# A change to a kernel

A Trainium2 kernel in raw Bass. Each change is traced through the code before it is run; then its result is given, and at the end why.

## The inputs

From the reference program:

~~~python
kernel_name = 'mk_conv_attn_hybrid_d2_conv_nhwc256_r2_813df9'
~~~

The reference program's inputs, by name, type and shape:

~~~text
x: float32 [2, 32, 32, 128]
L0_conv_qkv_w: float32 [128, 384]
L0_conv_qkv_b: float32 [384]
L0_conv_rpb: float32 [8, 13, 13]
L0_conv_proj_w: float32 [128, 128]
L0_conv_proj_b: float32 [128]
L0_conv_g1_w: float32 [128, 32]
L0_conv_g1_b: float32 [32]
L0_conv_g2_w: float32 [32, 1]
L0_conv_g2_b: float32 [1]
L0_conv_ln_g: float32 [128]
L0_conv_ln_b: float32 [128]
L1_attn_Wt: float32 [128, 32]
L1_attn_Wx: float32 [128, 32]
L1_attn_bh: float32 [32]
L1_attn_Wa: float32 [32, 1]
L1_attn_ba: float32 [1]
L1_ffn_gate_w: float32 [128, 8]
L1_ffn_gate_b: float32 [8]
L1_ffn_w1: float32 [8, 128, 512]
L1_ffn_b1: float32 [8, 512]
L1_ffn_w2: float32 [8, 512, 128]
L1_ffn_b2: float32 [8, 128]
~~~

## The kernel

This version passes the check below. Parts that the changes do not touch are left out, as marked.

~~~python
from contextlib import ExitStack
import numpy as np
import concourse.bass as bass
from concourse import mybir
F32 = mybir.dt.float32
I32 = mybir.dt.int32
U32 = mybir.dt.uint32
ALU = mybir.AluOpType
ACT = mybir.ActivationFunctionType
AX = mybir.AxisListType.X
P = 128
B, HT, WD, C = 2, 32, 32, 128
NT = B * HT * WD
L = HT * WD
ROWS = P // WD
NB = NT // P
# ... lines 17 to 21 left out
NG = 4
TOP, INNER, BOTTOM = range(3)
KEY_ROWS = (ROWS + HALO, ROWS + 2 * HALO, ROWS + HALO)
HW = WD // 2
HQ = P // 2
KW_COLS = HW + HALO
STRIP = HT * KW_COLS
KEYS = tuple(rows * KW_COLS for rows in KEY_ROWS)
KMAX = KEYS[INNER]
# ... lines 31 to 37 left out
RS = 16
BS = RS // 2
# ... lines 40 to 42 left out
QPG = P // U
# ... lines 44 to 53 left out
HL = L // 2
# ... lines 55 to 58 left out
_COLS = [("wqe", C), ("wqo", C), ("wk", C), ("wv", C), ("g1w", GH), ("bqe", 1), ("bqo", 1), ("bk", 1), ("bg1", 1),
         ("g2w", NG), ("g2b", 1), ("bv", C), ("ident", P),
         ("proj", 2 * C), ("sel", NG),
         ("lng", C), ("lnb", C), ("wt", U), ("wx4", P), ("wa", 2 * U), ("gate", NE), ("gateb", NE),
# ... lines 63 to 81 left out
    n, half = divmod(k, 2)
    row, rows = (0, 1) if n == 0 else (HT - 1, 1) if n == BPI else (ROWS * n - HALO, ROWS + 2)
# ... lines 84 to 104 left out
def rsqrt_estimate(nc, link, y, half, w):
    link(nc.vector.tensor_scalar(w.bitcast(I32), half.bitcast(I32), 1, None, ALU.arith_shift_right))
    link(nc.vector.tensor_scalar(y.bitcast(I32), w.bitcast(I32), -1.0, float(0x5F3759DF - (1 << 22) - (1 << 31)),
                                 ALU.mult, ALU.add))
# ... lines 109 to 115 left out
def rsqrt_one(nc, link, y, half, w):
    link(nc.vector.tensor_scalar(w.bitcast(I32), half.bitcast(I32), 1, None, ALU.arith_shift_right))
    link(nc.vector.tensor_scalar(y.bitcast(I32), w.bitcast(I32), -1.0, float(0x5F3759DF - (1 << 22) - (1 << 31)), ALU.mult, ALU.add))
# ... lines 119 to 121 left out
BEGIN = dict(zip(range(RS, NR), [2, 4] + [6 + 3 * k for k in range(12)] + [42, 44]))
# ... lines 123 to 128 left out
        self.block, self.half, self.first, self.units = block, half, first, units
        self.last = first + units - 1
# ... lines 131 to 171 left out
def round_at(t, step):
    return next((rho for rho in range(RS, NR) if step(rho) == t), None)
def block_at(t, step):
    return next((j for j in range(BS, NB) if step(j) == t), None)
def turn_at(t):
    return next(((rho, c) for rho in range(RS, NR) for c in range(CHUNKS)
# ... lines 178 to 184 left out
def turn_uses(t):
    n = sum(r < t for r in ROWS_STEPS)
    n += sum(turn_step(rho, c) < t for rho in range(RS, NR) for c in range(CHUNKS))
    return n + sum(phase_step(p, 2 + half) < t for p in range(NB) for half in range(2))
def sixth_writes(t):
    n = sum(values_step(rho) < t for rho in range(RS, NR))
    return n + sum(phase_step(p, 5) < t for p in range(NB))
def sixth_reads(t):
    n = sum(values_step(2 * j + 1) < t for j in range(BS, NB))
    return n + sum(phase_step(p, 5) < t for p in range(NB))
def misc_uses(t):
    n = sum((sums_step(j) < t) + (spread_step(j) < t) + (project_step(j) < t) for j in range(BS, NB))
    return n + sum(phase_step(p, k) < t for p in range(NB) for k in (8, 9, 10))
def program(nc, cst_d, xT_d, x_d, top_d, inner_d, bottom_d, w1_d, w2_d, b2_d, count_d, xbuf_d, out_d):
    with ExitStack() as ctx:
# ... lines 200 to 204 left out
        def c_(name, lo=0, hi=None):
            a, b = CST[name]
            return cst[:, a + lo:(a + hi if hi is not None else b)]
        xT = sb("xT", [P, 2 * B * STRIP])
# ... lines 209 to 220 left out
        def key_columns(frm, half):
            return bank(frm).rearrange("p (r w) -> p r w", w=WD)[:, :, first_col(half):first_col(half) + KW_COLS]
# ... lines 223 to 239 left out
        size = max(btab_cols + 3 * NG * KMAX + 2 * CHUNKS * NG * P, 2 * NE * FF + TILES * C + 2 * PLACED * P)
# ... lines 241 to 245 left out
        prob = [back[:, o + i * NG * KMAX:o + (i + 1) * NG * KMAX].rearrange("p (g k) -> p g k", g=NG)
                for i in range(3)]
        o += 3 * NG * KMAX
        pts = [back[:, o + i * CHUNKS * NG * P:o + (i + 1) * CHUNKS * NG * P].rearrange("p (c k) -> p c k", c=CHUNKS)
# ... lines 250 to 260 left out
        ots = [sb(f"ots{i}", [P, 2 * P]) for i in range(2)]
        otn = [sb(f"otn{i}", [P, 2 * P]) for i in range(2)]
        mn = [sb(f"mn{i}", [P, NG]) for i in range(3)]
# ... lines 264 to 267 left out
        k4 = sb("k4", [P, NT])
# ... lines 269 to 301 left out
        ps = ctx.enter_context(nc.psum_tensor("ps", [P, 8 * 512], F32))
        def bank(i, lo=0, hi=512):
            return ps[:, 512 * i + lo:512 * i + hi]
# ... lines 305 to 310 left out
        q_ready, k_ready, v_ready, g1_ready = sem("q_ready"), sem("k_ready"), sem("v_ready"), sem("g1_ready")
        gz_done, gt_ready = sem("gz_done"), sem("gt_ready")
        s_done, n_ready, p_ready, pt_done = sem("s_done"), sem("n_ready"), sem("p_ready"), sem("pt_done")
        ptd_ready, pta_ready, pv_done = sem("ptd_ready"), sem("pta_ready"), sem("pv_done")
        ots_ready, z_done, rz_ready, zt_done = sem("ots_ready"), sem("z_done"), sem("rz_ready"), sem("zt_done")
        otn_ready, proj_done, y_ready = sem("otn_ready"), sem("proj_done"), sem("y_ready")
# ... lines 317 to 320 left out
        ln_scale, ln_rows, ln_last = sem("ln_scale"), sem("ln_rows"), sem("ln_last")
        t_ready = [sem(f"t_ready{i}") for i in range(4)]
        tT_done, tT_ready = sem("tT_done"), sem("tT_ready")
        k4_done, k4_ready, q4_done, q4_ready = sem("k4_done"), sem("k4_ready"), sem("q4_done"), sem("q4_ready")
# ... lines 325 to 340 left out
        rows_8, rows_12, rows_14, rows_15 = (project_step(j) + 1 for j in (11, 13, 14, 15))
        SCALES = (0, 0, rows_8 + 1, rows_12, rows_14, rows_15, rows_15 + 2)
# ... lines 343 to 369 left out
        def _(sp):
            sp.dma_start(cst[:, 0:CST_FIRST], cst_d[:, 0:CST_FIRST]).then_inc(ld_cst, 16)
            def load_strips(i):
                img, lo = i // 2 * 2 * STRIP, i % 2 * STRIP // 2
                to, frm = (t[:, img:img + 2 * STRIP].rearrange("p (s k) -> p s k", s=2)[:, :, lo:lo + STRIP // 2]
                           for t in (xT, xT_d))
                sp.dma_start(to, frm).then_inc(ld_xT[i], 16)
# ... lines 377 to 400 left out
            def fetch(to, lo, hi, c0, c1, done):
                src = xbuf_d[lo * P:hi * P, c0:c1].rearrange("(n p) c -> p n c", p=P)
                sp.dma_start(to[:, lo:hi, :], src).then_inc(done, 16)
# ... lines 404 to 417 left out
        def _(pool):
# ... lines 419 to 426 left out
            def turns(lo, hi):
                y, half, w = lny[:, lo:hi], lnh[:, lo:hi], lnw[:, lo:hi]
                for _ in range(3):
                    chain(nc.gpsimd.tensor_tensor(w, y, half, ALU.mult))
                    chain(nc.gpsimd.tensor_tensor(w, w, y, ALU.mult))
                    chain(nc.gpsimd.tensor_scalar(w, w, -1.5, 1.0, ALU.add, ALU.mult))
                    chain(nc.gpsimd.tensor_tensor(y, w, y, ALU.mult))
                chain.end()
            def scale_rows(n, lo, hi, plain=False):
                pool.wait_ge(ln_scale, n)
                if plain:
                    turns(lo, hi)
                for j in range(lo, hi):
                    last = nc.gpsimd.tensor_scalar(y_all[:, j, :], y_all[:, j, :], mvs[:, j, 0:1], lny[:, j:j + 1],
                                                   ALU.subtract, ALU.mult)
                chain(last)
                chain.end()
            def weigh_rows(name, op, lo, hi, done=False):
                rows = y_all[:, lo:hi, :]
                last = nc.gpsimd.tensor_tensor(rows, rows, c_(name)[:, None, :].broadcast_to([P, hi - lo, C]), op)
                if done:
                    last.then_inc(ln_rows, 1)
                else:
                    chain(last)
                    chain.end()
            def normal_rows(n, lo, hi, plain=False):
                pool.wait_ge(ln_last, n)
                if plain:
                    turns(lo, hi)
                for j in range(lo, hi):
                    last = nc.gpsimd.tensor_scalar(x_all[:, j, :], y_all[:, j, :], mvs[:, j, 0:1], lny[:, j:j + 1],
# ... lines 458 to 468 stand in the diff
                img = GROUPS[GROUP_AT[u]].block // BPI
                if u >= DEPTH:
                    pool.wait_ge(h_used, u - DEPTH + 1)
                if u in KEYS_NEEDED:
                    pool.wait_ge(k4_ready, KEYS_NEEDED[u])
                    pool.wait_ge(q4_ready, KEYS_NEEDED[u])
                for n, (at, k0, keys, m, _, _) in enumerate(tiles_of_unit(u)):
                    lo, hi = pool_part(u, n)
                    if lo < hi and n < own_tiles(u):
                        last = nc.gpsimd.tensor_scalar(ring[u % DEPTH][:, at + lo:at + hi],
                                                       k4[:, img * L + k0 + lo:img * L + k0 + hi], q4[:, m:m + 1],
                                                       1.0, ALU.add, ALU.mult)
# ... lines 481 to 486 left out
            def scatter(i):
# ... lines 488 to 491 left out
                    pool.wait_ge(xn_ready, NB)
                    pool.wait_ge(ld_xe[0], 16)
                nc.gpsimd.indirect_dma_start(xbuf_d, bass.IndirectOffsetOnAxis(ap=slots[i % 2][:, :], axis=0),
                                             rec[i % 2][:, :], None, bounds_check=NE * CAP - 1,
# ... lines 496 to 502 stand in the diff
                if p is not None:
                    scatter(p)
                for u in sums_at(t):
                    key_query_sums(u)
                p = query_block(t, 6)
# ... lines 508 to 535 stand in the diff
                pool.wait_ge(prb_ready, min(q, 2) + 1)
                for k in range(5 * q, 5 * q + 5):
                    last = nc.gpsimd.tensor_scalar(b2w[:, k, :], b2w[:, k, :], prb[:, k:k + 1], 1.0, ALU.mult, ALU.mult)
                last.then_inc(b2w_ready, 1)
            def send(k):
# ... lines 541 to 556 left out
        def _(pe):
# ... lines 558 to 561 left out
            def own_tokens(i, half):
                at = i // 2 * 2 * STRIP + half * STRIP + i % 2 * STRIP // 2
                off = half * HW - first_col(half)
                return xT[:, at:at + STRIP // 2].rearrange("p (r w) -> p r w", w=KW_COLS)[:, :, off:off + HW]
            def query_key_rows(w, i, to, done):
                for half in range(2):
                    out = (bank(to).rearrange("p (r w) -> p r w", w=WD)[:, :, half * HW:(half + 1) * HW] if w == "wk" else
                           bank(to, half * 256, (half + 1) * 256).rearrange("p (r w) -> p r w", w=HW))
                    last = nc.tensor.matmul(out, c_(w), own_tokens(i, half), start=True, stop=True)
                last.then_inc(done, 1)
# ... lines 572 to 576 left out
            def value_rows(group, to):
                img, first = group // VGROUPS, group % VGROUPS * 4
                for n in range(min(4, VB - first)):
                    row, rows, half = value_window(first + n)
                    at = (2 * img + half) * STRIP + row * KW_COLS
                    last = nc.tensor.matmul(bank(to, n * C, (n + 1) * C)[0:rows * KW_COLS, :],
                                            xT[:, at:at + rows * KW_COLS], c_("wv"), start=True, stop=True)
                return last
            def gate_rows(to):
                for i in range(4):
                    pe.wait_ge(ld_xT[i], 16)
                    for half in range(2):
                        out = bank(to)[i * GH:(i + 1) * GH, :].rearrange("p (r w) -> p r w", w=WD)
                        last = nc.tensor.matmul(out[:, :, half * HW:(half + 1) * HW], c_("g1w"), own_tokens(i, half),
                                                start=True, stop=True)
                last.then_inc(g1_done, 1)
            def gate_sums(to):
                pe.wait_ge(g1_ready, 1)
                for k in range(4):
                    last = nc.tensor.matmul(bank(to, k * NG, (k + 1) * NG), g1[:, k * P:(k + 1) * P], c_("g2w"),
                                            start=True, stop=True)
                last.then_inc(gz_done, 1)
            def score(rho, g, to):
                j, r = divmod(rho, 2)
                img, at = divmod(j, BPI)
                n = KEYS[kind_of(j)]
                dims = slice(g * HP, (g + 1) * HP)
                for half in range(2):
                    q0 = at // 4 * 512 + half * 256 + at % 4 * HQ
                    k0 = half * STRIP + first_row(j) * KW_COLS
                    last = nc.tensor.matmul(bank(to, 0, n)[half * HQ:(half + 1) * HQ, :],
                                            q_par[r][dims, q0:q0 + HQ], kT[dims, k0:k0 + n], start=True, stop=True)
                return last
            def scores(rho):
# ... lines 611 to 618 stand in the diff
                    last = score(rho, g, 2 + g % 2)
                last.then_inc(pair_done, 1)
            def turn_chunk(rho, c, to):
                lo, hi = chunk_keys(rho // 2, c)
                for g in range(NG):
                    last = nc.tensor.transpose(bank(to, g * P, (g + 1) * P)[0:hi - lo, :], prob[rho % 3][:, g, lo:hi],
                                               c_("ident"))
                return last
            def turn_probs(rho, c):
                j, r = divmod(rho, 2)
                if c == 0:
                    pe.wait_ge(p_ready, NG * (rho + 1))
# ... lines 631 to 633 left out
            def turn_probs_late(rho, c):
                if c == 0:
                    pe.wait_ge(p_ready, NG * (rho + 1))
# ... lines 637 to 639 left out
            def value_products(rho):
                j, r = divmod(rho, 2)
                out = bank(6, r * P, (r + 1) * P).rearrange("p (r w) -> p r w", w=WD)
                for half in range(2):
                    for c in range(CHUNKS):
                        lo, hi = chunk_keys(j, c)
                        for g in range(NG):
                            at = g * P + half * HQ
                            last = nc.tensor.matmul(out[g * HP:(g + 1) * HP, :, half * HW:(half + 1) * HW],
                                                    vals[0:hi - lo, value_block(j, c, half), 2 * g + r, :],
                                                    pts[r][0:hi - lo, c, at:at + HQ].rearrange("p (r w) -> p r w", w=HW),
                                                    start=(c == 0), stop=(c == CHUNKS - 1))
                return last
            def values(rho):
                pe.wait_ge(ptd_ready, rho + 1)
                pe.wait_ge(pta_ready, rho + 1)
                if rho < RPI:
                    pe.wait_ge(v_ready, values_needed(rho // 2))
                if rho % 2 == 0 and rho:
                    pe.wait_ge(ots_ready, rho // 2)
                value_products(rho).then_inc(pv_done, 1)
            def values_late(t, rho):
                if rho == RS:
                    pe.wait_ge(ots_ready, BS)
# ... lines 664 to 668 left out
            def head_sums(j):
                for r in range(2):
                    last = nc.tensor.matmul(bank(7, r * NG, (r + 1) * NG), ots[j % 2][:, r * P:(r + 1) * P],
                                            c_("sel"), start=True, stop=True)
                return last
            def sums(j):
                pe.wait_ge(ots_ready, j + 1)
                if j:
                    pe.wait_ge(y_ready, j)
                    if 2 * j + 1 in VALUES_AT:
                        pe.wait_ge(v_ready, 4 + VALUES_AT.index(2 * j + 1))
                else:
                    pe.wait_ge(ld_rest, 16)
                    pe.wait_ge(gt_ready, 1)
                head_sums(j).then_inc(z_done, 1)
# ... lines 684 to 688 left out
            def sums_late(t, j):
                pe.wait_ge(sixth_read, sixth_reads(values_step(2 * j + 1)) + 1)
                if j == BS:
                    pe.wait_ge(y_ready, BS)
# ... lines 693 to 710 left out
                return last
            def project(j):
                pe.wait_ge(otn_ready, j + 1)
                project_heads(j).then_inc(proj_done, 1)
            def project_late(t, j):
# ... lines 716 to 722 stand in the diff
            def key_half(half, to):
                pe.wait_ge(tT_ready, half + 1)
                nc.tensor.matmul(bank(to), c_("wx4"), xT[:, half * 512:(half + 1) * 512],
                                 start=True, stop=True).then_inc(k4_done, 1)
            def query_columns(half, to):
                pe.wait_ge(tT_ready, half + 1)
                by4 = xT[:, half * HL:(half + 1) * HL].rearrange("p (m g) -> p g m", g=QPG)
                for g in range(QPG):
                    last = nc.tensor.matmul(bank(to, 0, P)[g * U:(g + 1) * U, :], c_("wt"), by4[:, g, :],
                                            start=True, stop=True)
                last.then_inc(q4_done, 1)
# ... lines 734 to 743 left out
            pe.wait_ge(pads_ready, 1)
            for rho in range(RS):
                if rho + 1 < RS:
                    scores(rho + 1)
                if rho >= 3 and rho % 2:
# ... lines 749 to 754 stand in the diff
                turn_probs(rho, 1)
                if rho == RS - 2:
                    pe.wait_ge(n_ready, NG * (RS - 1) + 1)
                    turn_tokens(0, 0)
                if rho >= 2 and rho % 2 == 0:
                    spread((rho - 2) // 2)
                if rho == 0:
                    pe.wait_ge(v_ready, 2)
                    gate_rows(7)
                if rho == 1:
                    gate_sums(7)
# ... lines 766 to 775 stand in the diff
            pe.wait_ge(pta_ready, RS)
            query_key_rows("wqo", 2, 4, q_done)
            project(BS - 1)
            pe.wait_ge(ptd_ready, RS)
            query_key_rows("wk", 2, 5, k_done)
            def energies(t, half):
# ... lines 782 to 790 left out
                for at, _, keys, _, row, c in (tiles if keys_whole(t) else tiles[half * QPG:(half + 1) * QPG]):
                    to, at = (half, at + half * HL) if keys_whole(t) else (n % 2, at)
                    last = nc.tensor.matmul(bank(to)[c * U:(c + 1) * U, :],
# ... lines 794 to 807 left out
            def turn_main(p, half):
# ... lines 809 to 814 left out
                to = 5 if p == NB - 1 and half else 4
                for k in range(4):
                    last = nc.tensor.transpose(bank(to, k * P, (k + 1) * P),
                                               pm[:, (4 * half + k) * P:(4 * half + k + 1) * P], c_("ident"))
                last.then_inc(turn_done if to == 4 else last_turned, 1)
# ... lines 820 to 846 left out
            def keep_clock(n, to):
                for _ in range(n):
                    nc.tensor.matmul(bank(to, 0, P), c_("ident"), c_("tri"), start=True, stop=True)
# ... lines 850 to 854 left out
            for t in range(END):
                if t == 1:
                    keep_clock(16, 6)
                if t == KEYS_1 + 1:
                    pe.wait_ge(q_ready, 6)
                    turn_tokens(1, 3)
                    pe.wait_ge(k4_ready, 1)
                    query_columns(1, 2)
                    pe.wait_ge(k_ready, 3)
                    key_half(1, 5)
# ... lines 865 to 880 left out
                if t == ENTRY:
                    pe.wait_ge(n_ready, NG * (RPI + 3))
                    query_key_rows("wqe", 3, 2, q_done)
                    query_key_rows("wqo", 3, 3, q_done)
                if t == ENTRY + 3:
                    pe.wait_ge(n_ready, NG * (RPI + 4))
# ... lines 887 to 900 left out
                if t == TOKENS_2:
                    pe.wait_ge(n_ready, NG * NR)
                    turn_tokens(2, 3)
                if t == KEYS_2:
                    key_half(2, 2)
                    query_columns(2, 3)
# ... lines 907 to 909 left out
                if t == rows_15 + 4:
                    query_columns(3, 3)
                if t == rows_15 + 5:
                    pe.wait_ge(q4_ready, 4)
                    key_half(3, 3)
# ... lines 915 to 989 left out
        def _(act):
            act.wait_ge(small_ready, 1)
            def query_rows(img, i, r, frm):
                act.wait_ge(q_done, 4 * img + 2 * i + r + 1)
                nc.scalar.activation(q_par[r][:, i * 512:(i + 1) * 512], bank(frm), ACT.Identity,
                                     bias=sbq[:, r:r + 1], scale=SCALE).then_inc(q_ready, 1)
            def soften(rho, gs):
                j, r = divmod(rho, 2)
                n = KEYS[kind_of(j)]
                for g in gs:
                    act.wait_ge(n_ready, NG * rho + g + 1)
                    p = prob[rho % 3][:, g, 0:n]
                    nc.scalar.activation(p, p, ACT.Exp, bias=mn[rho % 3][:, g:g + 1],
                                         scale=-1.0).then_inc(p_ready, 1)
            def turned(rho):
                act.wait_ge(pt_done, CHUNKS * rho + 1)
                if rho >= 2:
                    act.wait_ge(pv_done, rho - 1)
                n = chunk_keys(rho // 2, 0)[1]
                nc.scalar.activation(pts[rho % 2][0:n, 0, :], bank(4)[0:n, :], ACT.Copy).then_inc(pta_ready, 1)
            def heads_out(j):
                act.wait_ge(pv_done, 2 * j + 2)
                if j >= 2:
                    act.wait_ge(otn_ready, j - 1)
                nc.scalar.activation(ots[j % 2][:, :], bank(6, 0, 2 * P), ACT.Copy).then_inc(ots_ready, 1)
            def tokens_out(half, frm):
                act.wait_ge(tT_done, half + 1)
                nc.scalar.activation(xT[:, half * 512:(half + 1) * 512], bank(frm), ACT.Copy).then_inc(tT_ready, 1)
            def keys_out(half, frm):
                act.wait_ge(k4_done, half + 1)
                nc.scalar.activation(k4[:, half * 512:(half + 1) * 512], bank(frm), ACT.Copy).then_inc(k4_ready, 1)
# ... lines 1021 to 1023 left out
            soften(0, range(NG))
            for rho in range(RS):
                if rho >= 2 and rho % 2 == 0:
                    heads_out((rho - 2) // 2)
                if rho + 1 < RS:
                    soften(rho + 1, (0, 1))
                turned(rho)
                if rho + 1 < RS:
                    soften(rho + 1, (2, 3))
                if rho == RS - 2:
                    tokens_out(0, 0)
                if rho == 0:
                    act.wait_ge(g1_done, 1)
                    nc.scalar.activation(g1, bank(7), ACT.Relu, bias=c_("bg1")).then_inc(g1_ready, 1)
                if rho == 1:
                    act.wait_ge(gz_done, 1)
                    nc.scalar.activation(gt[:, :].rearrange("p (g k) -> p k g", g=NG),
                                         bank(7, 0, NB).rearrange("p (k g) -> p k g", g=NG), ACT.Tanh,
# ... lines 1042 to 1048 stand in the diff
                    known = 1 if t < NEW_KEYS[1] else 2
                    act.wait_ge(k4_ready, known)
                    act.wait_ge(q4_ready, known)
                    if t >= DEPTH:
                        act.wait_ge(h_used, t - DEPTH + 1)
                    for at, k0, keys, m, _, _ in tiles[own:]:
                        last = nc.scalar.activation(ring[t % DEPTH][:, at:at + keys], k4[:, k0:k0 + keys], ACT.Tanh,
                                                    bias=q4[:, m:m + 1])
                if own:
                    to = tiles[own][0] if own < len(tiles) else QPG * L
# ... lines 1059 to 1066 left out
                    last = nc.scalar.activation(ring[t % DEPTH][:, 0:to], ring[t % DEPTH][:, 0:to], ACT.Tanh)
# ... lines 1068 to 1136 left out
        def _(dve):
# ... lines 1138 to 1143 left out
            def key_rows(i, frm):
                dve.wait_ge(k_done, i + 1)
                for half in range(2):
                    last = nc.vector.tensor_scalar(key_strip(half, i % 2), key_columns(frm, half), c_("bk"), None, ALU.add)
                last.then_inc(k_ready, 1)
            def query_rows(i, r, frm):
                dve.wait_ge(q_done, 2 * i + r + 1)
                at = i % 2 * 512
                nc.vector.tensor_scalar(q_par[r][:, at:at + 512], bank(frm), SCALE, sbq[:, r:r + 1], ALU.mult,
                                        ALU.add).then_inc(q_ready, 1)
            def value_rows(group, frm):
# ... lines 1155 to 1157 left out
                if first == 0:
                    nc.vector.tensor_tensor(vals[0:KW_COLS, 0:2, :, 0:HD],
                                            bank(frm, 0, 2 * C)[0:KW_COLS, :].rearrange("p (n h d) -> p n h d", n=2, h=NH),
                                            c_("bv").rearrange("p (h d) -> p h d", h=NH)[0:KW_COLS, None, :, :].broadcast_to(
                                                [KW_COLS, 2, NH, HD]), ALU.add)
                    first, n = 2, 2
                lo = first % 4
                return nc.vector.tensor_tensor(vals[0:keys, first:first + n, :, 0:HD],
                                               bank(frm, lo * C, (lo + n) * C)[0:keys, :].rearrange(
                                                   "p (n h d) -> p n h d", n=n, h=NH),
                                               c_("bv").rearrange("p (h d) -> p h d", h=NH)[0:keys, None, :, :].broadcast_to(
                                                   [keys, n, NH, HD]), ALU.add).then_inc(v_ready, 1)
            def bias_score(rho, g, frm):
                j, r = divmod(rho, 2)
                kind = kind_of(j)
                n = KEYS[kind]
                if g == 0 and 3 <= rho < RS + 3:
                    dve.wait_ge(pt_done, CHUNKS * (rho - 2))
                if g == 0 and rho >= RS + 3:
                    dve.wait_ge(turn_done, probs_before(rho - 3, CHUNKS - 1) + 1)
                nc.vector.tensor_tensor_reduce(out=prob[rho % 3][:, g, 0:n], in0=bank(frm, 0, n),
                                               in1=btab[kind][:, 2 * g + r, :], scale=-1.0, scalar=3e38,
# ... lines 1180 to 1187 stand in the diff
                for g in range(2 * pair, 2 * pair + 2):
                    bias_score(rho, g, 2 + g % 2)
            def turned(rho):
                dve.wait_ge(pt_done, CHUNKS * rho + 2)
                if rho >= 2:
                    dve.wait_ge(pv_done, rho - 1)
                lo, hi = chunk_keys(rho // 2, 1)
                nc.vector.tensor_copy(pts[rho % 2][0:hi - lo, 1, :], bank(5)[0:hi - lo, :]).then_inc(ptd_ready, 1)
            def turned_late(rho, c):
                dve.wait_ge(turn_done, probs_before(rho, c) + 1)
                if rho < RS + 2:
                    dve.wait_ge(pv_done, rho - 1)
# ... lines 1200 to 1220 left out
            def scale_heads(j):
                return nc.vector.tensor_tensor(otn[j % 2][:, :], ots[j % 2][:, :], bank(7, P, 3 * P), ALU.mult)
            def scaled(j):
                dve.wait_ge(zt_done, j + 1)
                dve.wait_ge(ots_ready, j + 1)
                if j >= 2:
                    dve.wait_ge(proj_done, j - 1)
                scale_heads(j).then_inc(otn_ready, 1)
# ... lines 1229 to 1231 left out
            def gate_heads(j):
                return nc.vector.scalar_tensor_tensor(y_all[:, j, :], bank(7, 3 * P, 4 * P), gate[:, j:j + 1], x_all[:, j, :],
                                                      ALU.mult, ALU.add)
            def gated(j):
                dve.wait_ge(proj_done, j + 1)
                gate_heads(j).then_inc(y_ready, 1)
# ... lines 1238 to 1240 left out
            def heads_out_late(t, j):
                dve.wait_ge(sixth_done, sixth_writes(t + 1))
                nc.vector.tensor_copy(ots[j % 2][:, :], bank(6, 0, 2 * P)).then_inc(sixth_read, 1)
            def row_stats(lo, hi):
                for j in range(lo, hi):
                    last = nc.vector.bn_stats(bns[:, j, :], y_all[:, j, :])
                link(last)
                for j in range(lo, hi):
                    last = nc.vector.bn_aggr(mvs[:, j, :], bns[:, j, :])
                link(last)
                link.end()
            def scale(lo, hi, half, w):
                a = slice(lo, hi)
                link(nc.vector.tensor_scalar(half, mvs[:, a, 1], 1e-5, 0.5, ALU.add, ALU.mult))
# ... lines 1255 to 1257 left out
            def estimate(lo, hi):
                a = slice(lo, hi)
                link(nc.vector.tensor_scalar(lnh[:, a], mvs[:, a, 1], 1e-5, 0.5, ALU.add, ALU.mult))
                rsqrt_estimate(nc, link, lny[:, a], lnh[:, a], lnw[:, a])
# ... lines 1262 to 1266 left out
            def normal_rows(to, lo, hi):
                for j in range(lo, hi):
                    last = nc.vector.tensor_scalar(to[:, j, :], y_all[:, j, :], mvs[:, j, 0:1], lny[:, j:j + 1],
                                                   ALU.subtract, ALU.mult)
                link(last)
                link.end()
            def weigh_rows(lo, hi):
                rows = y_all[:, lo:hi, :]
# ... lines 1275 to 1280 stand in the diff
            value_rows(0, 6)
            dve.wait_ge(ld_top, 16)
            bias_scores(0)
            dve.wait_ge(v_done, 2)
            value_rows(1, 7)
            dve.wait_ge(v_done, 3)
            value_rows(2, 6)
            for rho in range(RS):
                j = (rho - 2) // 2
                if rho + 1 < RS:
# ... lines 1291 to 1295 left out
                if rho == 2:
                    dve.wait_ge(gt_ready, 1)
                    link(nc.vector.tensor_scalar(gate[:, :], gt[:, :], 0.5, 0.5, ALU.mult, ALU.add))
                    dve.wait_ge(ld_rest, 16)
                    link(nc.vector.tensor_scalar(osum[:, :], c_("limit"), 0.5 + CAP, 1.0 / P, ALU.subtract, ALU.mult))
                    link.end()
                    dve.wait_ge(ld_x, 16)
                if rho >= 2 and rho % 2 == 0:
# ... lines 1304 to 1309 stand in the diff
                    dve.wait_ge(v_done, k + 1)
# ... lines 1311 to 1329 stand in the diff
                    dve.wait_ge(y_ready, 6)
                    row_stats(4, 6)
                    estimate(4, 6)
                    dve.sem_inc(ln_scale, 1)
                    link.end()
            def key_query_sums(u):
                if u >= DEPTH:
                    dve.wait_ge(h_used, u - DEPTH + 1)
                if u in KEYS_NEEDED:
                    dve.wait_ge(k4_ready, KEYS_NEEDED[u])
                    dve.wait_ge(q4_ready, KEYS_NEEDED[u])
                base = 2 * 512 if u >= T // 2 else 4 * 512
                for n, (at, k0, keys, m, _, _) in enumerate(tiles_of_unit(u)):
                    lo = pool_part(u, n)[1]
                    if lo < keys and n < own_tiles(u):
                        last = nc.vector.tensor_scalar(ring[u % DEPTH][:, at + lo:at + keys],
                                                       ps[:, base + k0 + lo:base + k0 + keys], q4[:, m:m + 1], None, ALU.add)
                last.then_inc(dve_sums, 1)
            def least(n):
# ... lines 1349 to 1351 left out
                if g.half == 0:
                    k = p % BPI
                    nc.vector.tensor_tensor_reduce(out=pmh[:, k, :], in0=bank(n % 2), in1=c_("ba").broadcast_to([P, HL]),
                                                   scale=-1.0, scalar=3e38, op0=ALU.add, op1=ALU.min,
# ... lines 1356 to 1359 left out
                if g.half == 1:
                    link(nc.vector.tensor_tensor_reduce(out=pm[:, HL:L], in0=bank(n % 2), in1=c_("ba").broadcast_to([P, HL]),
                                                        scale=-1.0, scalar=3e38, op0=ALU.add, op1=ALU.min,
# ... lines 1363 to 1367 left out
                nc.vector.tensor_tensor_reduce(out=pm[:, :], in0=ps[:, 0:L], in1=c_("ba").broadcast_to([P, L]),
                                               scale=-1.0, scalar=3e38, op0=ALU.add, op1=ALU.min,
# ... lines 1370 to 1376 left out
            def attended(t, p):
# ... lines 1378 to 1385 left out
                link(nc.vector.scalar_tensor_tensor(r[:, C:2 * C], bank(6, 2 * P, 2 * P + C), rzm[:, :], y_all[:, p, :],
                                                    ALU.mult, ALU.add))
# ... lines 1388 to 1394 left out
                link(nc.vector.tensor_scalar(sv[:, :], mv[:, 1:2], 1e-5, 0.5, ALU.add, ALU.mult))
# ... lines 1396 to 1405 left out
            def route(t, p):
                dve.wait_ge(misc_done, misc_uses(t + 1))
                lg, oha = bank(7, 64, 64 + NE), bank(7, 72, 72 + NE)
                if p < NB - 1:
                    link(nc.vector.tensor_tensor_reduce(out=lg, in0=bank(7, NH, NH + NE), in1=c_("gateb"), scale=1.0,
                                                        scalar=-3e38, op0=ALU.add, op1=ALU.max, accum_out=mx[:, :]))
                else:
                    link(nc.vector.scalar_tensor_tensor(lg, bank(7, NH, NH + NE), sy[:, :], c_("gateb"), ALU.mult, ALU.add))
# ... lines 1414 to 1421 left out
            def slotted(t, p):
# ... lines 1423 to 1427 left out
                link(nc.vector.scalar_tensor_tensor(past, over[:, :], NOWHERE, cum, ALU.mult, ALU.add))
                link(nc.vector.tensor_tensor_reduce(out=past, in0=past, in1=oh[:, :], scale=1.0, scalar=0.0,
                                                    op0=ALU.mult, op1=ALU.add, accum_out=slot[:, :]))
                link(nc.vector.tensor_scalar(slots[p % 2][:, :], slot[:, :], -1.0, None, ALU.add))
                dve.sem_inc(slot_ready, 1)
                if p == NB - 1:
                    dve.wait_ge(ld_count, 16)
                    for i in range(2):
                        a = slice(3 * i * P, 3 * i * P + (3 - i) * P)
                        nc.vector.tensor_scalar(place[:, a], count[:, a], slot[:, :], None,
                                                ALU.is_equal).then_inc(place_ready, 1)
# ... lines 1439 to 1456 stand in the diff
            scale_late(0, 4, 8)
            dve.sem_inc(ln_last, 1)
            link.end()
            normal_rows(y_all, 6, 8)
            weigh_rows(6, 8)
            row_stats(6, 8)
            scale_late(0, 6, 8)
            link.end()
            normal_rows(x_all, 6, 8)
            dve.sem_inc(t_ready[1], 1)
            for t in range(KEYS_1, END):
# ... lines 1468 to 1471 left out
                if t == KEYS_1:
                    tokens_out(1, 3)
                    dve.wait_ge(q4_done, 2)
                    nc.vector.tensor_scalar(q4[:, P:2 * P], bank(2, 0, P), c_("bh"), None, ALU.add).then_inc(q4_ready, 1)
                    keys_out(1, 5)
                if t == TOKENS_2:
                    tokens_out(2, 3)
                if t == KEYS_2:
                    keys_out(2, 2)
                    dve.wait_ge(q4_done, 3)
                    nc.vector.tensor_scalar(q4[:, 2 * P:3 * P], bank(3, 0, P), c_("bh"), None, ALU.add).then_inc(q4_ready, 1)
                if t == rows_15 + 3:
                    tokens_out(3, 3)
                if t == rows_15 + 4:
                    dve.wait_ge(q4_done, 4)
                    nc.vector.tensor_scalar(q4[:, 3 * P:4 * P], bank(3, 0, P), c_("bh"), None, ALU.add).then_inc(q4_ready, 1)
                if t == rows_15 + 5:
                    keys_out(3, 3)
# ... lines 1490 to 1504 left out
                if t in ROWS_STEPS:
                    dve.wait_ge(turn_done, turn_uses(t) + 1)
                    dve.wait_ge(pv_done, RPI)
# ... lines 1508 to 1539 left out
                if t == rows_8:
                    dve.wait_ge(misc_read, misc_uses(t))
                    row_stats(8, 12)
                if t == rows_8 + 1:
                    scale_late(t, 8, 12)
                    dve.sem_inc(ln_scale, 1)
# ... lines 1546 to 1552 stand in the diff
                    dve.sem_inc(ln_scale, 1)
# ... lines 1554 to 1560 stand in the diff
                    dve.sem_inc(ln_scale, 1)
# ... lines 1562 to 1575 stand in the diff
                    normal_rows(x_all, 15, NB)
                    dve.sem_inc(t_ready[3], 1)
            def weights(i):
                lo, hi = PARTS[i]
                dve.wait_ge(ld_xr[i], 16)
                nc.vector.tensor_copy(dest[:, lo:hi], xr[:, lo:hi, C + NE]).then_inc(dest_ready, 1)
                dve.wait_ge(ge_ready, i + 1)
                link(nc.vector.tensor_reduce(zg[:, lo:hi], lge[:, lo:hi, :], AX, ALU.add))
# ... lines 1584 to 1586 left out
            def slots_out(e):
# ... lines 1588 to 1590 left out
                for group in groups:
                    for k in group:
                        dve.wait_ge(w2_done, group[-1] + 1)
                        nc.vector.scalar_tensor_tensor(ye[:, k, :], slot_bank(k), prb[:, k:k + 1], b2w[:, k, :],
                                                       ALU.mult, ALU.add).then_inc(ye_ready, 1)
# ... lines 1596 to 1602 left out
                    nc.vector.tensor_tensor(y, fill[:, 0:n, :], xr[:, group[0]:group[0] + n, 0:C],
                                            ALU.add).then_inc(y_out, n)
# ... lines 1605 to 1610 left out
def _layouts(i):
# ... lines 1612 to 1617 left out
    proj = np.zeros((NG, HP, 2, C), f)
    proj[:, :HD] = a["L0_conv_proj_w"].reshape(NG, 2, HD, C).transpose(0, 2, 1, 3)
    proj[0, HD, 0] = a["L0_conv_proj_b"]
    sel = np.zeros((NG, HP, NG), f)
    sel[np.arange(NG), HD, np.arange(NG)] = 1.0
# ... lines 1623 to 1627 left out
    g2 = np.zeros((NG, GH, NG), f)
    g2[np.arange(NG), :, np.arange(NG)] = a["L0_conv_g2_w"].reshape(1, GH)
    parts = {
        "wqe": heads(qkv[:, :C], 0), "wqo": heads(qkv[:, :C], 1), "wk": qkv[:, C:2 * C], "wv": qkv[:, 2 * C:],
        "g1w": a["L0_conv_g1_w"], "bqe": col(heads(qb[None, :C], 0)), "bqo": col(heads(qb[None, :C], 1)),
        "bk": col(qb[C:2 * C]), "bv": rows(qb[2 * C:]), "ident": np.eye(P, dtype=f), "bg1": col(np.tile(a["L0_conv_g1_b"], NG)),
        "g2w": g2.reshape(P, NG), "g2b": rows(a["L0_conv_g2_b"]), "proj": proj.reshape(P, 2 * C),
        "sel": sel.reshape(P, NG), "lng": rows(a["L0_conv_ln_g"]),
        "lnb": rows(a["L0_conv_ln_b"]), "wt": a["L1_attn_Wt"], "wx4": np.tile(a["L1_attn_Wx"], (1, QPG)),
# ... lines 1637 to 1663 left out
    return {
        "cst": cst, "xT": np.concatenate(strips, axis=1), "x": np.ascontiguousarray(x),
# ... lines 1666 to 1682 left out
~~~

## The check

Each version is built for the chip and then run in the instruction-level simulator with its race detector on. The run must end, and the outputs must be finite and agree with the reference within bounds. A version can fail by a data race, a semaphore race, a deadlock, NaN or inf, wrong values, a read of memory that it has not written, or a refusal by the build. The simulator fills memory that was never written with NaN and refuses most reads of bytes that still belong to an earlier tile. The race detector takes semaphore waits and drains, with what follows from them, as order. Queue order serves between TensorE's matmuls and transposes, except in the row-tile case below; on another engine it does not order a compute instruction's write after an earlier compute instruction's read, whatever the distance. It also counts as data races, when nothing orders them, two engines on one PSUM bank and 32-partition quadrant, reads included; two matmuls from different row tiles of one tiling mode into one bank and quadrant; and two Pool instructions in which different Q7 cores both read or both write the same 16 partitions, the cores being counted from each operand's start partition. A wait on an engine's compute instruction covers its earlier compute instructions. Most reads of SBUF or PSUM bytes last written under another tensor's name are refused, padding included.

## Change 1, to the kernel above

~~~diff
--- before.py
+++ after.py
@@ -458,11 +458,12 @@
                                                    ALU.subtract, ALU.mult)
                 last.then_inc(t_ready[lo // 4], 1)
             pool.wait_ge(ld_rest, 16)
-            scale_rows(1, 0, 4, plain=True)
-            weigh_rows("lng", ALU.mult, 0, 4)
-            weigh_rows("lnb", ALU.add, 0, 4, done=True)
-            normal_rows(1, 0, 4, plain=True)
-            scale_rows(2, 4, 6, plain=True)
+            for n in range(2):
+                scale_rows(n + 1, 2 * n, 2 * n + 2, plain=True)
+                weigh_rows("lng", ALU.mult, 2 * n, 2 * n + 2)
+                weigh_rows("lnb", ALU.add, 2 * n, 2 * n + 2, done=True)
+                normal_rows(n + 1, 2 * n, 2 * n + 2, plain=True)
+            scale_rows(3, 4, 6, plain=True)
             weigh_rows("lng", ALU.mult, 4, 6)
             weigh_rows("lnb", ALU.add, 4, 6, done=True)
             def key_query_sums(u):
@@ -496,7 +497,7 @@
                                              oob_is_err=False).then_inc(scattered[i % 2], 16)
             key_query_sums(1)
             key_query_sums(2)
-            normal_rows(2, 4, 6)
+            normal_rows(3, 4, 6)
             key_query_sums(3)
             for t in range(KEYS_1, END):
                 p = query_block(t, 12)
@@ -508,28 +509,28 @@
                 if p is not None:
                     normed(p)
                 if rows_8 + 2 <= t < rows_8 + 6:
-                    scale_rows(3, t - rows_8 + 6, t - rows_8 + 7)
+                    scale_rows(4, t - rows_8 + 6, t - rows_8 + 7)
                 if t == rows_8 + 6:
                     weigh_rows("lng", ALU.mult, 8, 12)
                 if t == rows_8 + 7:
                     weigh_rows("lnb", ALU.add, 8, 12, done=True)
                 if rows_12 < t <= rows_12 + 4:
-                    normal_rows(3, t - rows_12 + 7, t - rows_12 + 8)
+                    normal_rows(4, t - rows_12 + 7, t - rows_12 + 8)
                 if rows_12 < t <= rows_12 + 2:
-                    scale_rows(4, t - rows_12 + 11, t - rows_12 + 12)
+                    scale_rows(5, t - rows_12 + 11, t - rows_12 + 12)
                 if t == rows_12 + 3:
                     weigh_rows("lng", ALU.mult, 12, 14)
                 if t == rows_12 + 4:
                     weigh_rows("lnb", ALU.add, 12, 14, done=True)
                 if t == rows_14 + 1:
-                    scale_rows(5, 14, 15)
+                    scale_rows(6, 14, 15)
                     weigh_rows("lng", ALU.mult, 14, 15)
                     weigh_rows("lnb", ALU.add, 14, 15, done=True)
                 if rows_14 + 2 <= t < rows_14 + 4:
-                    normal_rows(4, t - rows_14 + 10, t - rows_14 + 11)
+                    normal_rows(5, t - rows_14 + 10, t - rows_14 + 11)
                 if t == rows_15 + 1:
-                    normal_rows(5, 14, 15)
-                    scale_rows(6, 15, NB)
+                    normal_rows(6, 14, 15)
+                    scale_rows(7, 15, NB)
                     weigh_rows("lng", ALU.mult, 15, NB)
                     weigh_rows("lnb", ALU.add, 15, NB, done=True)
             def weighted_bias(q):
@@ -611,8 +612,7 @@
                 if rho:
                     pe.wait_ge(n_ready, NG * rho)
                 for g in range(NG):
-                    last = score(rho, g, g)
-                last.then_inc(s_done, 1)
+                    score(rho, g, g).then_inc(s_done, 1)
             def score_pair(rho, pair):
                 pe.wait_ge(n_ready, NG * rho + 2 * pair)
                 for g in range(2 * pair, 2 * pair + 2):
@@ -716,7 +716,7 @@
                 misc_free(t)
                 project_heads(j).then_inc(misc_done, 1)
             def turn_tokens(half, to):
-                pe.wait_ge(t_ready[half], (1, 2, 4, 4)[half])
+                pe.wait_ge(t_ready[half], (2, 2, 4, 4)[half])
                 for k in range(4):
                     last = nc.tensor.transpose(bank(to, k * P, (k + 1) * P), x_all[:, 4 * half + k, :], c_("ident"))
                 last.then_inc(tT_done, 1)
@@ -749,6 +749,10 @@
                     project((rho - 3) // 2)
                 if rho:
                     values(rho - 1)
+                if rho == RS - 1:
+                    pe.wait_ge(n_ready, NG * RS)
+                    query_columns(0, 1)
+                    key_half(0, 2)
                 turn_probs(rho, 0)
                 if rho >= 2 and rho % 2 == 0:
                     sums((rho - 2) // 2)
@@ -766,10 +770,7 @@
                 if rho in VALUES_AT:
                     pe.wait_ge(y_ready, (rho - 1) // 2)
                     value_rows(3 + VALUES_AT.index(rho), 7).then_inc(v_done, 1)
-            pe.wait_ge(n_ready, NG * RS)
-            query_columns(0, 1)
             values(RS - 1)
-            key_half(0, 2)
             sums(BS - 1)
             query_key_rows("wqe", 2, 3, q_done)
             spread(BS - 1)
@@ -1042,7 +1043,6 @@
                                          bias=hg2b[:, :], scale=0.5).then_inc(gt_ready, 1)
             act.wait_ge(q4_done, 1)
             nc.scalar.activation(q4[:, 0:P], bank(1, 0, P), ACT.Identity, bias=c_("bh")).then_inc(q4_ready, 1)
-            heads_out(BS - 1)
             def hidden_units(t):
                 tiles, own = tiles_of_unit(t), own_tiles(t)
                 if own < len(tiles):
@@ -1180,8 +1180,8 @@
                                                op0=ALU.add, op1=ALU.min,
                                                accum_out=mn[rho % 3][:, g:g + 1]).then_inc(n_ready, 1)
             def bias_scores(rho):
-                dve.wait_ge(s_done, rho + 1)
                 for g in range(NG):
+                    dve.wait_ge(s_done, NG * rho + g + 1)
                     bias_score(rho, g, g)
             def bias_pair(rho, pair):
                 dve.wait_ge(pair_done, 2 * (rho - RS) + pair + 1)
@@ -1275,6 +1275,12 @@
                 link(nc.vector.tensor_tensor(rows, rows, c_("lng")[:, None, :].broadcast_to([P, hi - lo, C]), ALU.mult))
                 link(nc.vector.tensor_tensor(rows, rows, c_("lnb")[:, None, :].broadcast_to([P, hi - lo, C]), ALU.add))
                 link.end()
+            def tokens_out(half, frm):
+                dve.wait_ge(tT_done, half + 1)
+                nc.vector.tensor_copy(xT[:, half * 512:(half + 1) * 512], bank(frm)).then_inc(tT_ready, 1)
+            def keys_out(half, frm):
+                dve.wait_ge(k4_done, half + 1)
+                nc.vector.tensor_copy(k4[:, half * 512:(half + 1) * 512], bank(frm)).then_inc(k4_ready, 1)
             key_rows(0, 2)
             key_rows(1, 5)
             dve.wait_ge(v_done, 1)
@@ -1304,6 +1310,8 @@
                     inverse(j)
                 if rho >= 3 and rho % 2:
                     gated((rho - 3) // 2)
+                if rho == RS - 1:
+                    keys_out(0, 2)
                 turned(rho)
                 if rho in VALUES_AT:
                     k = 3 + VALUES_AT.index(rho)
@@ -1311,19 +1319,18 @@
                     value_rows(k, 7)
                 if rho >= 2 and rho % 2 == 0:
                     scaled(j)
-                if rho == 8:
-                    dve.wait_ge(y_ready, 3)
-                    row_stats(0, 3)
-                if rho == 9:
-                    dve.wait_ge(y_ready, 4)
-                    row_stats(3, 4)
-                    estimate(0, 4)
+                if rho in (5, 9):
+                    lo = (rho - 5) // 2
+                    dve.wait_ge(y_ready, lo + 2)
+                    row_stats(lo, lo + 2)
+                    estimate(lo, lo + 2)
                     dve.sem_inc(ln_scale, 1)
                     link.end()
-                if rho == 12:
-                    dve.wait_ge(ln_rows, 1)
-                    row_stats(0, 4)
-                    estimate(0, 4)
+                if rho in (8, 12):
+                    lo = (rho - 8) // 2
+                    dve.wait_ge(ln_rows, lo // 2 + 1)
+                    row_stats(lo, lo + 2)
+                    estimate(lo, lo + 2)
                     dve.sem_inc(ln_last, 1)
                     link.end()
                 if rho == 13:
@@ -1439,18 +1446,13 @@
                 link(nc.vector.scalar_tensor_tensor(osum[:, :], oha, ohw[:, :], osum[:, :], ALU.is_equal, ALU.add))
                 dve.sem_inc(misc_read, 1)
                 link.end()
-            def tokens_out(half, frm):
-                dve.wait_ge(tT_done, half + 1)
-                nc.vector.tensor_copy(xT[:, half * 512:(half + 1) * 512], bank(frm)).then_inc(tT_ready, 1)
-            def keys_out(half, frm):
-                dve.wait_ge(k4_done, half + 1)
-                nc.vector.tensor_copy(k4[:, half * 512:(half + 1) * 512], bank(frm)).then_inc(k4_ready, 1)
-            keys_out(0, 2)
+            dve.wait_ge(pv_done, 2 * BS)
+            nc.vector.tensor_copy(ots[(BS - 1) % 2][:, :], bank(6, 0, 2 * P)).then_inc(ots_ready, 1)
             inverse(BS - 1)
-            dve.wait_ge(ln_rows, 2)
+            scaled(BS - 1)
+            dve.wait_ge(ln_rows, 3)
             dve.wait_ge(y_ready, 7)
             row_stats(4, 7)
-            scaled(BS - 1)
             gated(BS - 1)
             dve.wait_ge(y_ready, BS)
             row_stats(7, 8)
@@ -1546,7 +1548,7 @@
                     link.end()
                 if t == rows_12:
                     dve.wait_ge(misc_read, misc_uses(t))
-                    dve.wait_ge(ln_rows, 3)
+                    dve.wait_ge(ln_rows, 4)
                     row_stats(8, 14)
                     scale_late(t, 8, 14)
                     dve.sem_inc(ln_last, 1)
@@ -1554,7 +1556,7 @@
                     link.end()
                 if t == rows_14:
                     dve.wait_ge(misc_read, misc_uses(t))
-                    dve.wait_ge(ln_rows, 4)
+                    dve.wait_ge(ln_rows, 5)
                     row_stats(12, 15)
                     scale_late(t, 12, 15)
                     dve.sem_inc(ln_last, 1)
@@ -1562,14 +1564,14 @@
                     link.end()
                 if t == rows_15:
                     dve.wait_ge(misc_read, misc_uses(t))
-                    dve.wait_ge(ln_rows, 5)
+                    dve.wait_ge(ln_rows, 6)
                     row_stats(14, NB)
                     scale_late(t, 14, NB)
                     dve.sem_inc(ln_last, 1)
                     dve.sem_inc(ln_scale, 1)
                     link.end()
                 if t == rows_15 + 2:
-                    dve.wait_ge(ln_rows, 6)
+                    dve.wait_ge(ln_rows, 7)
                     row_stats(15, NB)
                     scale_late(t, 15, NB)
                     link.end()
~~~

### Trace

1. The diff, in order.
 - Pool: rows 0-3 go in two pairs. The wait numbers on `ln_scale`, `ln_last` and `ln_rows` all move up by one later; buffers `y_all`, `x_all`, `lny`, `lnh`, `lnw`, `mvs`.
 - PE `scores`: `s_done` is incremented per group; banks 0-3.
 - PE `turn_tokens`: the wait on `t_ready[0]` becomes 2.
 - PE: `query_columns(0, 1)` and `key_half(0, 2)` move into rho = 15; banks 1 and 2.
 - ACT: `heads_out(BS - 1)` is removed.
 - DVE `bias_scores`: waits per group.
 - DVE: `tokens_out` and `keys_out` are defined earlier, and `keys_out(0, 2)` runs at rho = 15.
 - DVE: statistics of rows 0-3 run at rho 5, 8, 9 and 12.
 - DVE: the last copy of bank 6 into `ots` is on DVE, `scaled(7)` is earlier, and the late `ln_rows` waits are renumbered.

2. Counts for the row pairs.
 - DVE gives `ln_scale` 1 at rho 5, 2 at rho 9, 3 at rho 13, then 4 at rows_8 + 1, 5 at rows_12, 6 at rows_14, 7 at rows_15. Pool waits 1, 2, 3, 4, 5, 6, 7 for rows 0-1, 2-3, 4-5, 8-11, 12-13, 14, 15.
 - `ln_last` gets 1 at rho 8, 2 at rho 12, 3 after the loop, then 4, 5, 6. Pool's `normal_rows` asks for 1, 2, 3, 4, 5, 6.
 - `ln_rows` gets one per `done=True`: 1, 2, 3, 4, 5, 6, 7. DVE asks for 1 and 2 at rho 8 and 12, 3 after the loop, then 4, 5, 6, 7.
 All three agree.

3. Does the pairwise interleave deadlock? Pool stops at `ln_last` 1 before rows 2-3. DVE gives it at rho 8 after `ln_rows` 1, which needs only `ln_scale` 1 from rho 5. Pool then needs `ln_scale` 2 from rho 9, and DVE at rho 12 needs `ln_rows` 2. `y_ready`: at rho 5, `lo` = 0 waits for 2, and `gated(1)` has been issued in the same trip. At rho 9, `lo` = 2 waits for 4, and `gated(3)` has been issued. No cycle here.

4. Do DVE and Pool collide on the small columns? At rho 8 `estimate(0, 2)` rewrites `lny`, `lnh` and `mvs` columns 0-1, which Pool read in `scale_rows(1, 0, 2)`. The wait `ln_rows` 1 follows Pool's `chain.end()` calls, so those reads are complete. At rho 9 DVE writes columns 2-3 while Pool may be in `normal_rows(1, 0, 2)`, on columns 0-1: disjoint bytes. At rho 12 `ln_rows` 2 orders columns 2-3. For `x_all`, `gate_heads(j)` read it before `y_ready`, which DVE waited on before the increment of `ln_scale`. Pool's next pair touches other rows than the unchained `last` of `normal_rows`. Closed.

5. `t_ready`: `lo // 4` gives 0 for lo = 0 and for lo = 2, so two increments, and `(2, 2, 4, 4)[0]` is 2. A value of 2 means both pairs are written, since both come in order from Pool. `t_ready[1]` still gets one from Pool's `normal_rows(3, 4, 6)` and one from DVE.

6. Per-group scores. For rho = 0, `s_done` reaches 1, 2, 3, 4; `bias_scores` waits for `NG * rho + g + 1`, the same. For rho = 15 it is 61 to 64. Could DVE read bank g while PE writes it? The increment sits on the half = 1 matmul, after half = 0, and a wait covers earlier instructions. PE then writes bank g + 1, another bank. The next trip waits for `n_ready` `NG * rho` before bank 0 is rewritten. Different row tiles g go to different banks. The hunks show no other user of `s_done`; any in left-out lines cannot be seen.

7. PE at rho = 15. `values(14)` is followed by `pe.wait_ge(n_ready, NG * RS)`, that is 64, so all reads of banks 0-3 by DVE are done before banks 1 and 2 are written. That also separates score's row tiles from the new full-row matmuls. `query_columns` waits for `tT_ready` 1, from ACT's `tokens_out(0, 0)` at its rho = 14. ACT needs `pt_done` 29 and `n_ready` 64 before it. The former is PE's rho = 14 turn, and the latter is DVE's `bias_scores(15)` at DVE's rho = 14, which needs `pt_done` 26. `tT_done` 1 comes from `turn_tokens(0, 0)` in PE's rho = 14, which needs `t_ready[0]` 2, fed by DVE's rho = 12 and Pool. All are earlier than PE's rho = 15, so no cycle.

8. `keys_out(0, 2)` on DVE at rho 15 waits for `k4_done` 1. Before it comes `gated(6)`, which needs `proj_done` 7; PE runs `project(6)` before `values(14)` in that trip, and `project(6)` needs `scaled(6)` from DVE's rho = 14. Then PE reaches `key_half`, and only afterwards `turn_probs(15, ·)`, which DVE's `turned(15)` awaits. Order is consistent. The PSUM read with an SBUF write is a legal DVE copy, and `k4` was already written by DVE for this half. The q4 read of bank 1 stays on ACT behind `q4_done`.

9. Head copy of block 7 on DVE. It writes `ots[1]`, last read by `scale_heads(5)` on DVE and by `head_sums(5)` on PE. Is a DVE write after its own earlier read ordered? The queue does not count. `gated(5)` waits for `proj_done` 6; `project(5)` waits for `otn_ready` 6, which the read itself increments. So that read is complete at rho 13. PE's read of `ots[1]` precedes project(5) on PE and is covered by the same wait. ACT's earlier write of `ots[1]` is covered by `scaled(5)` waiting for `ots_ready` 6. Bank 6 is complete with `pv_done` 16, and `values_late` at RS waits for `ots_ready` 8.

10. `ots_ready` now has increments from two engines. Could DVE's increment stand in for an ACT one? DVE waited for `ots_ready` 7 in `scaled(6)` at rho 14, so all seven ACT increments precede it. A wait for 8 has one meaning. `scaled(7)` waits for `ots_ready` 8 itself, ordering its own read after the copy.

11. Tail. `inverse(7)` needs `sums(7)`, which needs `ots_ready` 8 and `y_ready` 7, both given. `scaled(7)` needs `zt_done` 8 from `spread(7)`, which comes before `project(7)` on PE. Nothing between needs Pool's `ln_rows` 3. Pool reaches `ln_rows` 3 before any `key_query_sums`, so the later wait closes too. `scaled(7)` waits for `proj_done` 6 before reusing `otn[1]`.

12. ACT loses waits `pv_done` 16 and `otn_ready` 6 with `heads_out(7)`. Printed later ACT code writes `q4`, `ring` behind `h_used`, and `prob` behind `n_ready`; none of it rests on those waits. ACT lines 1068 to 1136 are left out, so reuse of `pts` there cannot be followed.

13. Forecast: no fault stands in the printed lines. The riskiest access is DVE's write of `ots[1]`, closed by `dve.wait_ge(proj_done, j + 1)` in `gated(5)`, with the two-engine `ots_ready` closed by `scaled(6)`. The residue is unseen ACT code after the removed waits. A pass is expected.

Verdict before the run: it passes the check (chance of passing: 80 in 100).

### Result

The version passed the check. It also gave the right result on a Trainium2 chip.

## Why change 1 passed

A near version failed with a data race:

~~~text
PsumBankConflict: PSUM bank conflict (core 0): PE WRITE(ps) and the earlier PE WRITE(ps) both use PSUM bank 0, partitions 0-31, and nothing orders them: the earlier instruction is PE instruction #27 and engine PE is only synchronized with PE instructions through #20. PSUM collision: two Tensor Engine matmuls from different row tiles (stationary operands at SBUF partitions 0 and 32, tiling mode 32x64) write the same PSUM bank quadrant (partitions 0-63 and 0-63) without ordering. The PE array runs different row tiles of one tiling mode concurrently; on trn2 this is NRT error 1004 (PSUM_COLLISION) at 4 or more fp32 columns per matmul and silently wrong sums at 1-2 columns.
[cut]
~~~

From that version to this one (the hunks that bear on the fault; 7 others are left out):

~~~diff
--- before.py
+++ after.py
@@ -606,13 +606,12 @@
                     q0 = at // 4 * 512 + half * 256 + at % 4 * HQ
                     k0 = half * STRIP + first_row(j) * KW_COLS
-                    last = nc.tensor.matmul(bank(to, off, off + n)[half * HQ:(half + 1) * HQ, :],
+                    last = nc.tensor.matmul(bank(to, 0, n)[half * HQ:(half + 1) * HQ, :],
                                             q_par[r][dims, q0:q0 + HQ], kT[dims, k0:k0 + n], start=True, stop=True)
                 return last
             def scores(rho):
-                if rho >= 2:
-                    pe.wait_ge(n_ready, NG * (rho - 1))
+                if rho:
+                    pe.wait_ge(n_ready, NG * rho)
                 for g in range(NG):
-                    last = score(rho, g, 2 * (rho % 2) + g // 2, g % 2 * KMAX)
-                last.then_inc(s_done, 1)
+                    score(rho, g, g).then_inc(s_done, 1)
             def score_pair(rho, pair):
                 pe.wait_ge(n_ready, NG * rho + 2 * pair)
~~~

The place most easily broken is `scores`. For each `rho` it issues four groups whose stationary slice `dims = slice(g * HP, (g + 1) * HP)` starts in a different row tile, and no wait stands between them. The line `score(rho, g, g).then_inc(s_done, 1)` gives group g bank g, so two row tiles never meet in one bank. Between trips, `pe.wait_ge(n_ready, NG * rho)` holds the rewrite until DVE has read all four banks.

The near version wrote `score(rho, g, 2 * (rho % 2) + g // 2, g % 2 * KMAX)`. At `rho` = 0, groups 0 and 1 both went to bank 0, at column offsets 0 and KMAX. The message names PE against PE in bank 0, stationary operands at partitions 0 and 32, mode 32x64, partitions 0-63. The pair is likely groups 0 and 1, half 0, of the first trip. Disjoint columns do not help.

The deciding rule is in the message, and the Trainium skill's PSUM page states it too: different row tiles may not access one bank at the same time, and software must order them. That page gives measured error 1004 for it.

The rest holds through matched counts: `ln_scale` to 7, `ln_last` to 6, `ln_rows` to 7. The `ots[1]` write on DVE is covered by the `proj_done` wait in `gated(5)`.

The trace in hindsight. Step 6 decided it with "Different row tiles g go to different banks"; steps 2, 7, 9 and 10 close the semaphore, bank and `ots` risks, and their numbers recount correctly.

Step 4 is false in "`estimate(0, 2)` rewrites `lny`, `lnh` and `mvs`": `estimate` only reads `mvs`; `row_stats(0, 2)` writes it, and the same `ln_rows` wait precedes it.

Step 12 is false in "Printed later ACT code writes `q4`": that `q4` write stands before the removed `heads_out(BS - 1)`. The printed calls of `soften`, which writes `prob`, stand before it too, so of the three writes only that of `ring` is printed later.

Step 4 leans on `chain`, whose body is left out. Step 12 left the reuse of `pts` on ACT open, and step 6 left other users of `s_done`; the passing run settles both for the check.

To carry over. When matmul groups whose stationary operands start at different partitions are packed or repacked into PSUM, check that no two unordered row tiles of one tiling mode share a bank and quadrant; disjoint columns and queue order do not separate them.
